# A change to a kernel

A Trainium2 kernel in raw Bass. Each change is traced through the code before it is run; then its result is given, and at the end why.

## The inputs

From the reference program:

~~~python
kernel_name = 'mk_recurrent_d4_jaxref_r8_4d6f2a'
~~~

The reference program's inputs, by name, type and shape:

~~~text
L0_attn_x: float32 [16, 256, 128]
L0_attn_Wq: float32 [128, 512]
L0_attn_Wk: float32 [128, 512]
L0_attn_Wv: float32 [128, 512]
L0_attn_betas: float32 [1, 8, 1, 64]
L0_attn_Wo: float32 [512, 128]
L0_ffn_W_fc: float32 [512, 128]
L0_ffn_ln_w: float32 [512]
L0_ffn_ln_b: float32 [512]
L0_ffn_W_proj: float32 [128, 512]
L1_attn_W_qkv: float32 [128, 384]
L1_attn_b_qkv: float32 [384]
L1_attn_W_proj: float32 [128, 128]
L1_attn_b_proj: float32 [128]
L1_ffn_router_kernel_DE: float32 [128, 8]
L1_ffn_kernel_gating_EDF: float32 [8, 128, 256]
L1_ffn_kernel_up_EDF: float32 [8, 128, 256]
L1_ffn_kernel_down_EFD: float32 [8, 256, 128]
L2_attn_Wq: float32 [128, 128]
L2_attn_bq: float32 [128]
L2_attn_Wk: float32 [128, 128]
L2_attn_bk: float32 [128]
L2_attn_Wv: float32 [128, 128]
L2_attn_bv: float32 [128]
L2_attn_Wo: float32 [128, 128]
L2_attn_bo: float32 [128]
L2_attn_beta: float32 [1]
L2_ffn_wg: float32 [128, 8]
L2_ffn_w1: float32 [8, 128, 512]
L2_ffn_b1: float32 [8, 512]
L2_ffn_w2: float32 [8, 512, 128]
L2_ffn_b2: float32 [8, 128]
L3_attn_in_proj_w: float32 [512, 128]
L3_attn_conv_w: float32 [256, 4]
L3_attn_conv_b: float32 [256]
L3_attn_x_proj_w: float32 [96, 256]
L3_attn_dt_proj_w: float32 [256, 64]
L3_attn_dt_proj_b: float32 [256]
L3_attn_A_log: float32 [256, 16]
L3_attn_D: float32 [256]
L3_attn_out_proj_w: float32 [128, 256]
L3_ffn_Wq: float32 [128, 128]
L3_ffn_bq: float32 [128]
L3_ffn_Wk: float32 [128, 128]
L3_ffn_bk: float32 [128]
L3_ffn_Wv: float32 [128, 128]
L3_ffn_bv: float32 [128]
L3_ffn_Wo: float32 [128, 128]
L3_ffn_bo: float32 [128]
L3_ffn_Wg: float32 [128, 8]
L3_ffn_bg: float32 [8]
L3_ffn_W1: float32 [8, 128, 512]
L3_ffn_b1: float32 [8, 512]
L3_ffn_W2: float32 [8, 512, 128]
L3_ffn_b2: float32 [8, 128]
L3_ffn_g1: float32 [128]
L3_ffn_be1: float32 [128]
L3_ffn_g2: float32 [128]
L3_ffn_be2: float32 [128]
~~~

## The kernel

This version passes the check below. Parts that the changes do not touch are left out, as marked.

~~~python
from contextlib import ExitStack
import concourse.bass as bass
from concourse import mybir
ALU = mybir.AluOpType
ACT = mybir.ActivationFunctionType
AX = mybir.AxisListType.X
F32 = mybir.dt.float32
P = 128
NSEQ, T, D = 16, 256, 128
TILES = T // P
LN_EPS = 1e-5
LAYERS = 4
# ... lines 13 to 36 left out
    before = nc.snapshot_sems()
# ... lines 38 to 78 left out
DI, NS, DCONV, RANK = 256, 16, 4, 64
CI = DI // P
SG = 4
# ... lines 82 to 297 left out
        def sem(name):
            return layer_semaphore(nc, "l0_" + name)
# ... lines 300 to 637 left out
        def sem(name):
            return layer_semaphore(nc, "l1_" + name)
# ... lines 640 to 989 left out
        def sem(name):
            return layer_semaphore(nc, "l2_" + name)
# ... lines 992 to 1326 left out
        def sem(name):
            return layer_semaphore(nc, "l3_" + name)
# ... lines 1329 to 1712 left out
        def sem(name):
            return layer_semaphore(nc, "r3_" + name)
# ... lines 1715 to 1723 left out
        before, ones = sb("before", [P, P]), sb("ones", [P, P])
# ... lines 1725 to 1839 left out
            v.tensor_scalar(base[:, :], base[:, :], float(TPB), None, ALU.mult)
            v.drain()
            v.tensor_tensor(pos[:, :, :], pos[:, :, :], base[:, :].unsqueeze(1).to_broadcast([P, NTK, E3]), ALU.add)
            v.drain()
            for hot, slots in ((hot1, c.slot1), (hot2, c.slot2)):
                v.tensor_tensor(hot[:, :, :], hot[:, :, :], pos[:, :, :], ALU.mult)
                v.drain()
                v.tensor_reduce(slot[:, :], hot[:, :, :], AX, ALU.add)
                v.drain()
                v.tensor_copy(slots[:, :], slot[:, :])
                v.drain()
            v.drain().then_inc(slots_ready, 1)
            v.tensor_tensor(past[:, :, :], bcast(iota_tile[:, :], E3),
                            upto[0:1, :].unsqueeze(1).to_broadcast([1, NTAB, E3]), ALU.is_ge)
            v.drain()
            v.tensor_reduce(tile_e[:, :], past[:, :, :], AX, ALU.add)
            v.drain()
            v.tensor_scalar(tile_e[:, :], tile_e[:, :], float(E3 - 1), None, ALU.min)
            v.drain()
            v.tensor_copy(c.tab_e[:, :], tile_e[:, :])
def l3_mamba(nc, c):
    w = c.w3
    with ExitStack() as ctx:
        def sb(name, shape, dtype=F32):
            return ctx.enter_context(nc.sbuf_tensor("m3_" + name, shape, dtype))
        def sem(name):
            return layer_semaphore(nc, "m3_" + name)
        bank = [ctx.enter_context(nc.psum_tensor(f"m3_bank{i}", [P, 512], F32)) for i in range(8)]
        z_bank, u_bank, x_bank, dt_bank, out_bank = (bank[i] for i in (3, 4, 0, 1, 7))
        sum_bank = [bank[5 + i][:, :].rearrange("p (i t) -> p i t", i=CI) for i in range(2)]
        XD = RANK + 2 * NS
        NG = NS // SG
        PAD = DCONV - 1
        z_projT = sb("z_projT", [P, CI, P])
        u_projT = sb("u_projT", [P, CI, DCONV, P])
        x_projT = sb("x_projT", [P, CI, XD])
        dt_projT = sb("dt_projT", [RANK, CI, P])
        out_projT = sb("out_projT", [P, CI, D])
        negA = sb("negA", [P, CI, NS])
        xnT = sb("xnT", [P, 2, PAD + T])
        zg, xs, delta, du = (sb(k, [P, 2, CI, T]) for k in ("zg", "xs", "delta", "du"))
        xdbl = sb("xdbl", [RANK, T])
        bc = sb("bc", [XD, T])
        bc_d = nc.dram_tensor("m3_bc_rows", (2, 2 * NS, T), F32, kind="Internal").ap()
        bt, ct = sb("bt", [P, 2, SG, T]), sb("ct", [P, 2, SG, T])
        dv, dneg, ym = (sb(k, [P, CI, T]) for k in ("dv", "dneg", "ym"))
        dA = [sb("dA0", [P, NS, T]),
              c.w22[:, :, :, :].rearrange("p e k d -> p (e k d)").rearrange("p (s t) -> p s t", t=T)]
        st = [sb("state0", [P, NS, T]),
              c.w12[:, :, :].rearrange("p e f -> p (e f)").rearrange("p (s t) -> p s t", t=T)]
        raw_area = st[1][:, 0:5, :].rearrange("p m t -> p (m t)")
        in_proj = raw_area[:, 0:2 * CI * D].rearrange("p (c d) -> p c d", d=D)
        x_proj = raw_area[0:XD, 512:512 + DI]
        dt_proj = raw_area[:, 768:768 + CI * RANK].rearrange("p (c r) -> p c r", r=RANK)
        out_proj = raw_area[:, 896:896 + DI]
        u_proj = st[0][:, 0:CI * DCONV * P // T, :].rearrange("p m t -> p (m t)")\
            .rearrange("p (i k d) -> p i k d", i=CI, k=DCONV)
        raw_loaded = sem("raw_loaded")
        u_scaled = sem("u_scaled")
        weights_turned = sem("weights_turned")
        weights_ready = sem("weights_ready")
        a_exp = sem("a_exp")
        xnT_loaded = [sem(f"xnT{i}_loaded") for i in range(2)]
        u_in_psum = sem("u_in_psum")
        z_in_psum = sem("z_in_psum")
        zg_ready = sem("zg_ready")
        xs_ready = sem("xs_ready")
        xdbl_in_psum = sem("xdbl_in_psum")
        xdbl_ready = sem("xdbl_ready")
        bc_ready = sem("bc_ready")
        bc_stored = sem("bc_stored")
        bt_loaded = [sem(f"bt{i}_loaded") for i in range(2)]
        ct_loaded = [sem(f"ct{i}_loaded") for i in range(2)]
        dt_in_psum = sem("dt_in_psum")
        dt_taken = sem("dt_taken")
        dneg_ready = sem("dneg_ready")
        dlog_ready = sem("dlog_ready")
        delta_ready = sem("delta_ready")
        du_ready = sem("du_ready")
        dA_ready = sem("dA_ready")
# ... lines 1920 to 1925 stand in the diff
        s_taken = sem("s_taken")
        act_step = sem("act_step")
        block = ctx.enter_context(nc.Block())
        @block.tensor
        def _(pe):
            pe.wait_ge(c.w3_loaded, c.W3_ALL)
            pe.wait_ge(raw_loaded, 16 * len(c.w3_raw))
            for i in range(CI):
                nc.tensor.transpose(bank[1][:, i * P:(i + 1) * P], in_proj[:, CI + i, :], c.ident[:, :])
                nc.tensor.transpose(bank[2][:, i * XD:(i + 1) * XD], x_proj[:, i * P:(i + 1) * P], c.ident[0:XD, 0:XD])
                nc.tensor.transpose(bank[3][0:RANK, i * P:(i + 1) * P], dt_proj[:, i, :], c.ident[:, :])
                nc.tensor.transpose(bank[4][:, i * D:(i + 1) * D], out_proj[:, i * P:(i + 1) * P], c.ident[:, :])
            pe.wait_ge(u_scaled, 1)
            for i in range(CI):
                for k in range(DCONV):
                    done = nc.tensor.transpose(bank[5 + i][:, k * P:(k + 1) * P], u_proj[:, i, k, :], c.ident[:, :])
            done.then_inc(weights_turned, 1)
            pe.wait_ge(weights_ready, 1)
            def project_uz(n, par, count):
                pe.wait_ge(xnT_loaded[par], 16 * count)
                if later(n):
                    pe.wait_ge(zg_ready, n)
                for i in range(CI):
                    for k in range(DCONV):
                        done = nc.tensor.matmul(u_bank[:, i * T:(i + 1) * T], u_projT[:, i, k, :], xnT[:, par, k:k + T],
                                                start=(k == 0), stop=(k == DCONV - 1))
                done.then_inc(u_in_psum, 1)
                for i in range(CI):
                    done = nc.tensor.matmul(z_bank[:, i * T:(i + 1) * T], z_projT[:, i, :], xnT[:, par, PAD:],
                                            start=True, stop=True)
                done.then_inc(z_in_psum, 1)
            def project_x(n, par):
                pe.wait_ge(xs_ready, n + 1)
                if later(n):
                    pe.wait_ge(bc_ready, n)
                for i in range(CI):
                    done = nc.tensor.matmul(x_bank[0:XD, 0:T], x_projT[:, i, :], xs[:, par, i, :],
                                            start=(i == 0), stop=(i == CI - 1))
                done.then_inc(xdbl_in_psum, 1)
                pe.wait_ge(xdbl_ready, n + 1)
                if later(n):
                    pe.wait_ge(dt_taken, n)
                for i in range(CI):
                    done = nc.tensor.matmul(dt_bank[:, i * T:(i + 1) * T], dt_projT[:, i, :], xdbl[:, :],
                                            start=True, stop=True)
                done.then_inc(dt_in_psum, 1)
            def out_rows(n):
                pe.wait_ge(ym_ready, n + 1)
                pe.wait_ge(s_taken, n + 1)
                for a in range(TILES):
                    for i in range(CI):
                        done = nc.tensor.matmul(out_bank[:, a * D:(a + 1) * D], ym[:, i, a * P:(a + 1) * P],
                                                out_projT[:, i, :], start=(i == 0), stop=(i == CI - 1))
# ... lines 1979 to 1984 stand in the diff
                                                start=(g == 0 and k == 0 and i == 0), stop=(g == NG - 1 and k == SG - 1),
                                                skip_group_check=True)
                done.then_inc(group_summed, 1)
            project_uz(0, 0, 1)
            project_x(0, 0)
            pe.sem_inc(s_in_psum, 1)
            for i in range(CI):
                done = nc.tensor.matmul(sum_bank[1][:, i, :], c.ident[:, :], ym[:, i, :], start=(i == 0), stop=True,
                                        skip_group_check=True)
            done.then_inc(group_summed, 1)
            with pe.Fori(0, NSEQ // 2) as m:
                for par in range(2):
                    n = 2 * m + par
                    project_uz(n + 1, 1 - par, m + 1 + par)
                    out_rows(n)
                    project_x(n + 1, 1 - par)
                    for g in range(NG):
                        sum_group(n, par, g)
            out_rows(NSEQ)
        @block.scalar
        def _(act):
            v = nc.scalar
            act.wait_ge(c.w3_loaded, c.W3_ALL)
            v.activation(negA[:, :, :], w.A_log[:, :, :], ACT.Exp).then_inc(a_exp, 1)
            act.wait_ge(weights_ready, 1)
            def log_part(n, j):
                act.wait_ge(dneg_ready, 2 * n + j + 1)
                v.activation(dneg[:, :, :], dneg[:, :, :], ACT.Exp)
                v.drain()
                v.activation(dneg[:, :, :], dneg[:, :, :], ACT.Ln, bias=1.0).then_inc(dlog_ready, 1)
            def front(n, par):
                act.wait_ge(u_in_psum, n + 1)
                for i in range(CI):
                    done = v.activation(xs[:, par, i, :], u_bank[:, i * T:(i + 1) * T], ACT.Silu,
                                        bias=w.conv_b[:, i:i + 1])
                done.then_inc(xs_ready, 1)
                act.wait_ge(z_in_psum, n + 1)
                v.activation(zg[:, par, :, :].rearrange("p i t -> p (i t)"), z_bank[:, :], ACT.Silu).then_inc(zg_ready, 1)
                act.wait_ge(xdbl_in_psum, n + 1)
                v.activation(xdbl[:, :], x_bank[0:RANK, 0:T], ACT.Copy).then_inc(xdbl_ready, 1)
                if later(n):
                    act.wait_ge(bc_stored, 16 * n)
                v.activation(bc[RANK:, :], x_bank[RANK:XD, 0:T], ACT.Copy).then_inc(bc_ready, 1)
                log_part(n, 0)
                log_part(n, 1)
            def decays(n, par, g, i, first):
                if g == 0 and i == 0:
                    act.wait_ge(delta_ready, n + 1)
                if not first:
                    act.wait_ge(scanned, CI * NG * (n - 1) + CI * g + i + 1)
                for k in range(SG * g, SG * g + SG):
                    done = v.activation(dA[i][:, k, 1:T], delta[:, par, i, 1:T], ACT.Exp, scale=negA[:, i, k:k + 1])
                done.then_inc(dA_ready, 1)
            act.sem_inc(s_taken, 1)
            front(0, 0)
            for g in range(NG):
                for i in range(CI):
                    decays(0, 0, g, i, True)
            with act.Fori(0, NSEQ // 2) as m:
                for par in range(2):
                    n = 2 * m + par
                    act.wait_ge(ym_ready, n + 1)
                    front(n + 1, 1 - par)
                    act.wait_ge(s_in_psum, n + 2)
                    act.sem_inc(act_step, 1)
                    v.activation(c.s_all[:, bass.ds(TILES * n, TILES), :], out_bank[:, 0:TILES * D].rearrange("p (a d) -> p a d", d=D),
                                 ACT.Copy).then_inc(s_taken, 1)
                    for g in range(NG):
                        for i in range(CI):
                            decays(n + 1, 1 - par, g, i, False)
            act.wait_ge(s_in_psum, NSEQ + 2)
            v.activation(c.s_all[:, TILES * NSEQ:, :], out_bank[:, 0:TILES * D].rearrange("p (a d) -> p a d", d=D), ACT.Copy)
        @block.gpsimd
        def _(pool):
            def state_input(n, par, g):
                if g == 0:
                    pool.wait_ge(du_ready, n + 1)
                if later(n):
                    pool.wait_ge(group_summed, NG * (n - 1) + g + 2)
                pool.wait_ge(bt_loaded[g % 2], 16 * (NG // 2 * n + g // 2 + 1))
                for i in range(CI):
# ... lines 2066 to 2078 stand in the diff
                sp.dma_start(dst, src).then_inc(raw_loaded, 16)
            for i in range(2):
                sp.dma_start(xnT[:, i, PAD:], c.xnT_d[i]).then_inc(xnT_loaded[i], 16)
            def load_b(n, par, g):
                return sp.dma_start(bt[:, g % 2, :, :], bc_d[par, SG * g:SG * (g + 1), :].partition_broadcast(P))\
                    .then_inc(bt_loaded[g % 2], 16)
            def load_c(n, par, g):
                return sp.dma_start(ct[:, g % 2, :, :], bc_d[par, NS + SG * g:NS + SG * (g + 1), :].partition_broadcast(P))\
                    .then_inc(ct_loaded[g % 2], 16)
            sp.wait_ge(bc_ready, 1)
            sp.dma_start(bc_d[0], bc[RANK:, :]).then_inc(bc_stored, 16)
            sp.wait_ge(bc_stored, 16)
            load_b(0, 0, 0)
            load_b(0, 0, 1)
            load_c(0, 0, 0)
            load_c(0, 0, 1)
            sp.wait_ge(input_ready, 1)
            load_b(0, 0, 2)
            sp.wait_ge(input_ready, 2)
            load_b(0, 0, 3)
            with sp.Fori(0, NSEQ // 2) as m:
                for par in range(2):
                    n = 2 * m + par
                    sp.wait_ge(bc_ready, n + 2)
# ... lines 2103 to 2123 stand in the diff
                sp.wait_ge(bt_loaded[i], 16 * (NG // 2) * (NSEQ + 1))
                sp.wait_ge(ct_loaded[i], 16 * (NG // 2 * NSEQ + 1))
        @block.vector
        def _(dve):
            v = nc.vector
            for i in range(CI):
                v.memset(dA[i][:, :, 0:1], 0.0)
            v.memset(xnT[:, :, 0:PAD], 0.0)
            v.memset(ym[:, :, :], 0.0)
            v.memset(xs[:, 1, :, :], 0.0)
            v.memset(zg[:, 1, :, :], 0.0)
            dve.wait_ge(c.w3_loaded, c.W3_ALL)
            dve.wait_ge(raw_loaded, 16 * len(c.w3_raw))
            for i in range(CI):
                for k in range(DCONV):
                    done = v.tensor_scalar(u_proj[:, i, k, :], in_proj[:, i, :], w.conv[:, i, k:k + 1], None, ALU.mult)
            done.then_inc(u_scaled, 1)
            dve.wait_ge(a_exp, 1)
            v.tensor_scalar(negA[:, :, :], negA[:, :, :], -1.0, None, ALU.mult)
            dve.wait_ge(weights_turned, 1)
            v.tensor_copy(z_projT[:, :, :], bank[1][:, 0:CI * P].rearrange("p (i d) -> p i d", d=P))
            v.tensor_copy(x_projT[:, :, :], bank[2][:, 0:CI * XD].rearrange("p (i d) -> p i d", d=XD))
            v.tensor_copy(dt_projT[:, :, :], bank[3][0:RANK, 0:DI].rearrange("p (i d) -> p i d", d=P))
            v.tensor_copy(out_projT[:, :, :], bank[4][:, 0:CI * D].rearrange("p (i d) -> p i d", d=D))
            for i in range(CI):
                v.tensor_copy(u_projT[:, i, :, :], bank[5 + i][:, :].rearrange("p (k d) -> p k d", d=P))
            v.drain().then_inc(weights_ready, 2)
            def softplus_arg(src, j):
                for i in range(CI):
                    done = v.tensor_scalar(dv[:, i, :], src[:, i, :], w.dt_b[:, i:i + 1], None, ALU.add)
                if j == 0:
                    done.then_inc(dt_taken, 1)
                v.drain()
                v.scalar_tensor_tensor(out=dneg[:, :, :], in0=dv[:, :, :], scalar=-1.0, in1=dv[:, :, :],
                                       op0=ALU.mult, op1=ALU.min).then_inc(dneg_ready, 1)
            def softplus_sum(n, par, j):
                dve.wait_ge(dlog_ready, 2 * n + j + 1)
                done = v.scalar_tensor_tensor(out=delta[:, par, :, :], in0=dv[:, :, :], scalar=0.0, in1=dneg[:, :, :],
                                              op0=ALU.max, op1=ALU.add)
                if j == 1:
                    done.then_inc(delta_ready, 1)
                v.drain()
            def first_part(n):
                dve.wait_ge(dt_in_psum, n + 1)
                softplus_arg(dt_bank[:, :].rearrange("p (i t) -> p i t", i=CI), 0)
            def second_part(n, par):
                softplus_sum(n, par, 0)
                softplus_arg(delta[:, par, :, :], 1)
            def third_part(n, par):
                softplus_sum(n, par, 1)
                dve.wait_ge(xs_ready, n + 1)
                v.tensor_tensor(du[:, par, :, :], delta[:, par, :, :], xs[:, par, :, :], ALU.mult).then_inc(du_ready, 1)
            def scan(n, g, i):
                dve.wait_ge(dA_ready, CI * NG * n + CI * g + i + 1)
                if i == 0:
                    dve.wait_ge(input_ready, NG * n + g + 1)
                group = st[i][:, SG * g:SG * (g + 1), :].rearrange("p m t -> p (m t)")
                v.tensor_tensor_scan(group, dA[i][:, SG * g:SG * (g + 1), :].rearrange("p m t -> p (m t)"),
                                     group, 0.0, ALU.mult, ALU.add).then_inc(scanned, 1)
# ... lines 2183 to 2189 stand in the diff
            def gate(n, par):
                dve.wait_ge(group_summed, NG * n + 1)
                dve.wait_ge(s_in_psum, n + 1)
                for i in range(CI):
                    v.scalar_tensor_tensor(out=ym[:, i, :], in0=xs[:, par, i, :], scalar=w.skip[:, i:i + 1],
                                           in1=sum_bank[par][:, i, :], op0=ALU.mult, op1=ALU.add)
                v.drain()
                v.tensor_tensor(ym[:, :, :], ym[:, :, :], zg[:, par, :, :], ALU.mult).then_inc(ym_ready, 1)
            first_part(0)
            second_part(0, 0)
            third_part(0, 0)
            with dve.Fori(0, NSEQ // 2) as m:
                for par in range(2):
                    n = 2 * m + par
                    scan(n, 0, 0)
                    scan(n, 0, 1)
                    gate(n, 1 - par)
                    times_c(n, 0)
                    scan(n, 1, 0)
                    first_part(n + 1)
                    scan(n, 1, 1)
                    times_c(n, 1)
                    second_part(n + 1, 1 - par)
                    scan(n, 2, 0)
                    scan(n, 2, 1)
                    third_part(n + 1, 1 - par)
                    times_c(n, 2)
                    scan(n, 3, 0)
                    scan(n, 3, 1)
                    times_c(n, 3)
            gate(NSEQ, 1)
def l3_experts(nc, c):
    w = c.w3
    with ExitStack() as ctx:
        def sb(name, shape, dtype=F32):
            return ctx.enter_context(nc.sbuf_tensor("e3_" + name, shape, dtype))
        def sem(name):
            return layer_semaphore(nc, "e3_" + name)
        KF = F3 // P
        turn_bank = [ctx.enter_context(nc.psum_tensor(f"e3_turn{i}", [P, 512], F32)) for i in range(2)]
        hid_bank = [ctx.enter_context(nc.psum_tensor(f"e3_hid{i}", [P, KF, T], F32)) for i in range(2)]
        y_bank = [ctx.enter_context(nc.psum_tensor(f"e3_y{i}", [P, 512], F32)) for i in range(2)]
        xg = sb("xg", [P, 2, TILES, D])
        xgT = sb("xgT", [P, 2, T])
        w1, w2 = sb("w1", [P, 2, F3]), sb("w2", [P, 2, KF, D])
        b1, b2 = sb("b1", [P, 2, KF]), sb("b2", [P, 2, D])
        hid = sb("hid", [P, 2, KF, T])
        yo = sb("yo", [P, 2, TILES, D])
        xg_loaded = [sem(f"xg{i}_loaded") for i in range(2)]
        x1_loaded = sem("x1_loaded")
        xgT_in_psum = sem("xgT_in_psum")
        xgT_ready = sem("xgT_ready")
        weights_ready = sem("weights_ready")
        b2_ready = sem("b2_ready")
        pool_step = sem("pool_step")
        hid_in_psum = sem("hid_in_psum")
        hid_ready = sem("hid_ready")
        y_in_psum = sem("y_in_psum")
        yo_ready = sem("yo_ready")
        yo_stored = [sem(f"yo{i}_stored") for i in range(2)]
        block = ctx.enter_context(nc.Block())
        @block.sync
        def _(sp):
            def sorted_rows(dram, t):
                return dram[bass.ds(TPB * t, TPB), :].rearrange("(a p) d -> p a d", p=P)
            sp.dma_start(c.x1_all, c.x1_d[T:, :].rearrange("(t p) d -> p t d", p=P)).then_inc(x1_loaded, 16)
            first = sorted_rows(c.x_sorted, 0)
            sp.dma_start(xg[:, 0, :, :], first).then_inc(xg_loaded[0], 16)
            with sp.Fori(0, NT // 2) as m:
                for par in range(2):
                    t = 2 * m + par
                    src = sorted_rows(c.x_sorted, t + 1)
                    sp.wait_ge(xgT_in_psum, t + 1)
                    sp.dma_start(xg[:, 1 - par, :, :], src).then_inc(xg_loaded[1 - par], 16)
                    dst = sorted_rows(c.y_sorted, t)
                    sp.wait_ge(yo_ready, t + 3)
                    sp.dma_start(dst, yo[:, par, :, :]).then_inc(yo_stored[par], 16)
            sp.wait_ge(x1_loaded, 16)
            for i in range(2):
                sp.wait_ge(yo_stored[i], 16 * (NT // 2 + 1))
# ... lines 2270 to 2362 left out
        def sem(name):
            return layer_semaphore(nc, "f3_" + name)
# ... lines 2365 to 2519 left out
~~~

## The check

Each version is built for the chip and then run in the instruction-level simulator with its race detector on. The run must end, and the outputs must be finite and agree with the reference within bounds. A version can fail by a data race, a semaphore race, a deadlock, NaN or inf, wrong values, a read of memory that it has not written, or a refusal by the build. The simulator fills memory that was never written with NaN and refuses most reads of bytes that still belong to an earlier tile.

## Change 1, to the kernel above

~~~diff
--- before.py
+++ after.py
@@ -1920,6 +1920,7 @@
         input_ready = sem("input_ready")
         scanned = sem("scanned")
         cstate_ready = sem("cstate_ready")
+        pool_cstate_ready = sem("pool_cstate_ready")
         group_summed = sem("group_summed")
         ym_ready = sem("ym_ready")
         s_in_psum = sem("s_in_psum")
@@ -1979,6 +1980,8 @@
                 done.then_inc(s_in_psum, 1)
             def sum_group(n, par, g):
                 pe.wait_ge(cstate_ready, NG * n + g + 1)
+                if g % 2:
+                    pe.wait_ge(pool_cstate_ready, NG // 2 * n + g // 2 + 1)
                 for i in range(CI):
                     for k in range(SG):
                         done = nc.tensor.matmul(sum_bank[par][:, i, :], c.ident[:, :], st[i][:, SG * g + k, :],
@@ -2066,13 +2069,22 @@
                     done = nc.gpsimd.tensor_tensor(st[i][:, SG * g:SG * (g + 1), :], bt[:, g % 2, :, :],
                                                    du[:, par, i, :].unsqueeze(1).to_broadcast([P, SG, T]), ALU.mult)
                 done.then_inc(input_ready, 1)
+            def times_c(n, g):
+                pool.wait_ge(scanned, CI * NG * n + CI * g + 2)
+                pool.wait_ge(ct_loaded[g % 2], 16 * (NG // 2 * n + g // 2 + 1))
+                group = st[1][:, SG * g:SG * (g + 1), :]
+                nc.gpsimd.tensor_tensor(group, group, ct[:, g % 2, :, :], ALU.mult).then_inc(pool_cstate_ready, 1)
             for g in range(NG):
                 state_input(0, 0, g)
             with pool.Fori(0, NSEQ // 2) as m:
                 for par in range(2):
                     n = 2 * m + par
-                    for g in range(NG):
-                        state_input(n + 1, 1 - par, g)
+                    state_input(n + 1, 1 - par, 0)
+                    times_c(n, 1)
+                    state_input(n + 1, 1 - par, 1)
+                    state_input(n + 1, 1 - par, 2)
+                    times_c(n, 3)
+                    state_input(n + 1, 1 - par, 3)
         @block.sync
         def _(sp):
             for dst, src in zip((in_proj, x_proj, dt_proj, out_proj), c.w3_raw):
@@ -2103,21 +2115,21 @@
                     sp.dma_start(bc_d[1 - par], bc[RANK:, :]).then_inc(bc_stored, 16)
                     sp.wait_ge(bc_stored, 16 * (n + 2))
                     sp.dma_start(xnT[:, par, PAD:], c.xnT_d[n + 2]).then_inc(xnT_loaded[par], 16)
-                    sp.wait_ge(cstate_ready, NG * n + 1)
-                    load_c(n, par, 2)
-                    sp.wait_ge(cstate_ready, NG * n + 2)
-                    load_c(n, par, 3)
                     sp.wait_ge(input_ready, NG * n + 3)
                     load_b(n + 1, 1 - par, 0)
                     sp.wait_ge(input_ready, NG * n + 4)
                     load_b(n + 1, 1 - par, 1)
+                    sp.wait_ge(cstate_ready, NG * n + 1)
+                    load_c(n, par, 2)
+                    sp.wait_ge(group_summed, NG * n + 3)
+                    load_c(n, par, 3)
                     sp.wait_ge(input_ready, NG * n + 5)
                     load_b(n + 1, 1 - par, 2)
                     sp.wait_ge(cstate_ready, NG * n + 3)
                     load_c(n + 1, 1 - par, 0)
                     sp.wait_ge(input_ready, NG * n + 6)
                     load_b(n + 1, 1 - par, 3)
-                    sp.wait_ge(cstate_ready, NG * n + 4)
+                    sp.wait_ge(group_summed, NG * n + 5)
                     load_c(n + 1, 1 - par, 1)
             for i in range(2):
                 sp.wait_ge(xnT_loaded[i], 16 * (NSEQ // 2 + 1))
@@ -2183,7 +2195,7 @@
             def times_c(n, g):
                 v.drain()
                 dve.wait_ge(ct_loaded[g % 2], 16 * (NG // 2 * n + g // 2 + 1))
-                for i in range(CI):
+                for i in range(CI - g % 2):
                     group = st[i][:, SG * g:SG * (g + 1), :]
                     done = v.tensor_tensor(group, group, ct[:, g % 2, :, :], ALU.mult)
                 done.then_inc(cstate_ready, 1)
~~~

### Trace

**1. Hunks, in order.**
- Semaphores: a new `pool_cstate_ready`.
- `sum_group` (PE): odd g gains a wait on `pool_cstate_ready`; it reads st[0] and st[1] group g.
- Pool: a new `times_c` for st[1], odd g. It reads `ct[:, 1]` and waits on `scanned` and `ct_loaded[1]`. The loop is now si(n+1,0), tc(n,1), si(n+1,1), si(n+1,2), tc(n,3), si(n+1,3).
- SP: `load_b(n+1,0)` and `load_b(n+1,1)` move ahead of `load_c(n,2)` and `load_c(n,3)`. The waits before `load_c(n,3)` and `load_c(n+1,1)` change from `cstate_ready` to `group_summed`.
- DVE `times_c`: `range(CI - g % 2)`, so odd g covers only st[0].

**2. Semaphore counts.** CI=2, NG=4, SG=4. DVE issues scans as g0i0, g0i1, g1i0 and so on, so scan(n,g,1) is number 8n+2g+2. Pool waits `CI * NG * n + CI * g + 2`, which is 4 at n=0, g=1; 8 at n=0, g=3; and 128 at n=15, g=3. That matches the 16·8 scans. `pool_cstate_ready` rises by 1 per Pool product: (n,1) gives 2n+1 and (n,3) gives 2n+2. PE waits `NG // 2 * n + g // 2 + 1`, which is 2n+1 and 2n+2, and 32 at the end. `group_summed` receives one increment before the loop, so sum_group(n,g) brings it to 4n+g+2. SP's `NG * n + 3` therefore means sum_group(n,1), and `NG * n + 5` means sum_group(n,3).

**3. Does every element of st[1] get multiplied exactly once?** For g=0 and g=2, DVE's range is 2, so it covers st[0] and st[1]. For g=1 and g=3, DVE covers st[0] and Pool covers st[1]. `done` is bound in either case, because the range is at least 1. DVE still increments `cstate_ready` once per group, so the old targets 4n+g+1 stand.

**4. Can Pool's in-place product race on st[1]?** Before it, scan(n,g,1) writes the group, and `pool.wait_ge(scanned, ...)` closes on that instruction's own completion increment. After it, PE reads under `pool.wait_ge`'s counterpart, `pe.wait_ge(pool_cstate_ready, ...)`. The next writer is si(n+1,g), which waits `group_summed, NG * (n - 1) + g + 2`, with n+1 in place of n giving 4n+g+2, that is sum_group(n,g). Correction of wording: that PE line is simply the wait added in `sum_group`. On Pool itself, tc(n,1) is followed by si(n+1,1) on the same group. The Trainium skill's GPSIMD page says consecutive Pool instructions are no barrier between cores, but the semaphore wait through PE stands between them, and the operands share partitions core by core. The neighbours si(n+1,2) and tc(n,3) touch groups 2 and 3, which are disjoint.

**5. Does ct get overwritten while Pool still reads it?** Slot 1 holds C(n,1). `load_c(n,3)` waits for `group_summed` 4n+3, hence for sum_group(n,1). That sum waited for both `cstate_ready` 4n+2 (DVE's reader) and `pool_cstate_ready` 2n+1 (Pool's reader), so both reads are over. `load_c(n+1,1)` waits for 4n+5, which covers both readers of C(n,3) likewise. Slot 0 is read by DVE only, so `cstate_ready` 4n+1 before `load_c(n,2)` and 4n+3 before `load_c(n+1,0)` still suffice. The replaced `cstate_ready` waits would have missed Pool; the new ones do not.

**6. DMA counts on `ct_loaded[1]`.** Load (n,1) brings 16(2n+1), load (n,3) brings 16(2n+2). Each successor is issued only after consumers of its predecessor finished, so two loads are never in flight on one semaphore. The DMA page warns against exactly that overlap. Final wait 16·33=528: prologue load plus two per trip over 16 trips is 33.

**7. bt and `bc_d`.** `load_b(n+1,0)` follows `input_ready` 4n+3, meaning si(n,2), the last reader of bt[0]; `load_b(n+1,1)` follows si(n,3); the later two follow si(n+1,0) and si(n+1,1). Moving them earlier leaves `bc_stored` 16(n+2) still ahead of them. The store to `bc_d[par]` happens in trip n+1. It needs load_c(n,2) and load_c(n,3) finished: SP passed `cstate_ready` 4n+3 and `group_summed` 4n+5 in trip n, each implying the load landed. For load_b(n,3), `input_ready` 4n+4 was passed in trip n.

**8. Does the new Pool order deadlock?** Take n=0.
- si(1,0) needs `du_ready` 2, `group_summed` 2 and B(1,0). DVE reaches third_part(1) after scan(0,2,1); it needs input_ready 3, the decays, C(0,0) and C(0,1) (prologue loads), and front(1). None needs tc(0,1) on Pool.
- front(1) needs ym_ready 1, from gate(0), whose `group_summed` 1 is PE's preset. project_x(1) precedes sum_group(0,0) on PE.
- B(1,0) and B(1,1) need input_ready 3 and 4, from the Pool prologue, and SP has them before any C wait.
- tc(0,1) then runs, and sum_group(0,1) raises `group_summed` to 3. SP issues C(0,3); its wait before C(0,2) was times_c(0,0) only.
- si(1,1) needs `group_summed` 3 and B(1,1), both available. B(1,2) needs input_ready 5, already given by si(1,0).
- si(1,2) needs sum_group(0,2), which needs DVE times_c(0,2) with C(0,2), issued earlier.
- tc(0,3) needs scan(0,3,1) and C(0,3). Then sum_group(0,3), 5, and si(1,3) with B(1,3), issued after input_ready 6 and ahead of SP's wait for 5.

**9. Middle and last trips.** At n=7, the bc_ready wait of SP needs front(8), hence gate(7), `group_summed` 29 = sum_group(6,3), which needs tc(6,3). SP issued B(7,2) and C(6,3) in trip 6, so the chain runs back in time. DVE's times_c(7,1) needs C(7,1), issued after that same 29. At n=15, si(16,·) takes B(16,·), all loaded in that trip; gate(16) needs 65 = sum_group(15,3), which gets pool value 32.

**10. Other buffers.** third_part(n+1) overwrites du last read by si(n-1,3). DVE has passed scan(n,2,0) on `input_ready` 4n+3, a later Pool increment. sum_bank[par] rewriting still follows `cstate_ready` 4n+1, issued after gate(n).

**11. Legality.** Pool's operands are SBUF fp32 [P,4,256], with no PSUM operand. One more semaphore is used; the total of `layer_semaphore` stands in lines left out.

**12. Weighing.** No fault was met. The riskiest access is Pool's read of `ct[:, 1]` against SP's reload. It is closed by `sp.wait_ge(group_summed, NG * n + 3)` and `NG * n + 5`, joined with the PE wait on both product semaphores. The forecast is a pass, with the residual doubt on the unseen semaphore allocator.

Verdict before the run: it passes the check (chance of passing: 90 in 100).

### Result

The version passed the check. It also gave the right result on a Trainium2 chip.

## Why change 1 passed

A near version deadlocked:

~~~text
DeadlockException: Deadlock detected!
simulate(): machine quiescent with 40 timeline(s) still parked — deadlock:
  core 0 I-4088: parked on SemWait { wait: SyncWait { sync_type: semaphore, id: 143, ant_name: Some("m3_pool_cstate_ready"), wait_mode: sem_ge_reg, wait_value: None, wait_reg: Some("PE_tmp_4085") }, receive_overhead_ns: 29 }
  core 0 I-4379: parked on SemWait { wait: SyncWait { sync_type: semaphore, id: 145, ant_name: Some("m3_ym_ready"), wait_mode: sem_ge_reg, wait_value: None, wait_reg: Some("Activation_tmp_4280") }, receive_overhead_ns: 4 }
[cut]
~~~

From that version to this one:

~~~diff
--- before.py
+++ after.py
@@ -2116,12 +2116,12 @@
                     sp.wait_ge(bc_stored, 16 * (n + 2))
                     sp.dma_start(xnT[:, par, PAD:], c.xnT_d[n + 2]).then_inc(xnT_loaded[par], 16)
+                    sp.wait_ge(input_ready, NG * n + 3)
+                    load_b(n + 1, 1 - par, 0)
+                    sp.wait_ge(input_ready, NG * n + 4)
+                    load_b(n + 1, 1 - par, 1)
                     sp.wait_ge(cstate_ready, NG * n + 1)
                     load_c(n, par, 2)
                     sp.wait_ge(group_summed, NG * n + 3)
                     load_c(n, par, 3)
-                    sp.wait_ge(input_ready, NG * n + 3)
-                    load_b(n + 1, 1 - par, 0)
-                    sp.wait_ge(input_ready, NG * n + 4)
-                    load_b(n + 1, 1 - par, 1)
                     sp.wait_ge(input_ready, NG * n + 5)
                     load_b(n + 1, 1 - par, 2)
~~~

The easiest break is a cycle between SP's in-order waits and Pool's program order. In each trip Pool runs `state_input(n + 1, 1 - par, 0)` before `times_c(n, 1)`, so the product cannot run until B(n+1,0) has arrived. PE's `sum_group(n, par, 1)` waits `pool_cstate_ready`, and only then raises `group_summed` to 4n+3.

The near version placed `sp.wait_ge(group_summed, NG * n + 3)` ahead of `load_b(n + 1, 1 - par, 0)`. SP then waited for PE, PE for Pool's product, and Pool for SP's unissued load. At n=0 that is `group_summed` 3, `pool_cstate_ready` 1 and `bt_loaded[0]` 48. The message shows I-4088 parked on `m3_pool_cstate_ready`, likely the new wait in `sum_group`, and I-4379 on `m3_ym_ready`, likely the scalar engine held downstream. The lines for SP and Pool are cut.

Here both loads come first, behind `input_ready` 4n+3 and 4n+4, which the Pool products of that trip do not feed. The `group_summed` wait remains right for ct slot 1, because it covers both the DVE and Pool readers. The rule, that a wait must not precede on its queue the load its producer needs, comes from the code.

The trace in hindsight. The forecast was right. Step 8 decided it: "B(1,0) and B(1,1) need input_ready 3 and 4, from the Pool prologue, and SP has them before any C wait." That is exactly the order in which the near version differs. Step 12 named the ct reload as the riskiest access and did not repeat this order, but step 8 had closed it.

The recounts agree: scans reach 128, `pool_cstate_ready` 32, `group_summed` 65 for the last gate, and `ct_loaded[1]` 528.

Step 11 left the semaphore total open because those lines are left out; the successful build, simulation and chip run settle it for this version.

To carry over. When work moves to another engine and a DMA queue's reload wait is changed to follow it, trace the new wait back through that engine's program order and check that no load it needs is issued later on the same DMA queue.
